# A change to a kernel

A Trainium2 kernel in Tile for eight cores. Each change is traced through the code before it is run; then its result is given, and at the end why.

## The inputs

From the reference program:

~~~python
kernel_name = 'mk_adj_preln_d1_adj_256_281715'
_drawn_inputs = setup_float32
def setup_float32(seed: int = 0):
    np.random.seed(seed)
    _w = jnp.asarray
    def _rec_inputs():
        import jax
        import jax.numpy as jnp
        _gk = jax.random.key(0)
        x = -0.0005207 + 1.001 * jax.random.normal(jax.random.fold_in(_gk, 1), (8192, 256), jnp.float32)
        _a = jax.random.bernoulli(jax.random.fold_in(_gk, 2), 0.00195312, (8192, 8192))
        _a = jnp.logical_or(_a, jnp.eye(8192, dtype=bool))
        _af = _a.astype(jnp.float32)
        adj = _af
        return x, adj
    x, adj = _rec_inputs()
    def _L0_gnn_setup():
        import jax, jax.numpy as jnp
        import numpy as np
        N = 8192
        F = 256
        NEG_INF = -9000000000000000.0
        ALPHA = 0.2
        THRESH = 1e-06
        key = jax.random.key(0)
        k1, k2, k3, k4 = jax.random.split(key, 4)
        x = jax.random.normal(k1, (N, F), jnp.float32)
        h0 = jax.random.normal(k2, (N, F), jnp.float32)
        limit = float(np.sqrt(6.0 / (2 * F + 1)) * 1.414)
        a = jax.random.uniform(k3, (2 * F, 1), jnp.float32, -limit, limit)
        temp = jnp.zeros((5,), jnp.float32)
        adj = jax.random.bernoulli(k4, 0.005, (N, N)).astype(jnp.float32)
        adj = jnp.maximum(adj, jnp.eye(N, dtype=jnp.float32))
        return {'x': x, 'h0': h0, 'a': a, 'temp': temp, 'adj': adj, 'l': 1}
    _L0_gnn_all = _L0_gnn_setup()
    _L0_gnn_in = {k: v for k, v in _L0_gnn_all.items() if k in ('h0', 'a', 'temp', )}
    del _L0_gnn_all
    return {
        "x": x,
        "adj": adj,
        "L0_gnn_h0": _L0_gnn_in["h0"],
        "L0_gnn_a": _L0_gnn_in["a"],
        "L0_gnn_temp": _L0_gnn_in["temp"],
    }
def setup_float32(seed=0):
    import zlib
    import numpy as np
    out = dict(_drawn_inputs(seed))
    spreads = {'L0_gnn_temp': (0.0, 0.8)}
    factors = {}
    for name, (base, spread) in spreads.items():
        noise = np.random.default_rng([zlib.crc32(name.encode()), seed]).standard_normal(out[name].shape)
        drawn = base * np.exp(spread * noise) if base else spread * noise
        out[name] = jnp.asarray(drawn.astype(out[name].dtype))
    for name, factor in factors.items():
        out[name] = (out[name] * factor).astype(out[name].dtype)
    return out
def setup_inputs():
    return {k: jnp.asarray(v).astype(jnp.bfloat16) for k, v in setup_float32(0).items()}
~~~

## The kernel

This version passes the check below.

~~~python
import math
import concourse.tile as tile
from concourse import bass, mybir
F32 = mybir.dt.float32
BF = mybir.dt.bfloat16
I16 = mybir.dt.int16
I32 = mybir.dt.int32
A = mybir.AluOpType
AF = mybir.ActivationFunctionType
AX = mybir.AxisListType
P = 128
F = 256
T = 8
R = 8
C = 64
HW = 258
EPS = 1e-5
THRESH = 1e-6
CLAMP = 20.0
LSC = -53.0 * math.log(2.0)
ND = 4
NSTEP = 8
def input_shard_spec():
    rows = ("core_a", "core_b", "hbm")
    return {
        "x": (rows, None),
        "adj": (rows, None),
        "L0_gnn_h0": (rows, None),
    }
def kernel(tc: tile.TileContext, ins: dict, outs: list) -> None:
    nc = tc.nc
    x, adj, h0, a_in, temp = (
        ins["x"], ins["adj"], ins["L0_gnn_h0"], ins["L0_gnn_a"], ins["L0_gnn_temp"])
    out = outs[0]
    groups = [list(range(8))]
    E = mybir.EngineType
    with tc.manual_schedule(engines={E.PE, E.Activation, E.DVE}), tc.sbuf_pool(name="wp", bufs=1) as wp, tc.sbuf_pool(name="cp", bufs=1) as cp, \
            tc.sbuf_pool(name="hp", bufs=1) as hp:
        W = [wp.tile([P, 8, T * P], BF, name=f"W{s}") for s in range(NSTEP)]
        rbc = cp.tile([P, T * P], BF, name="rbc")
        ident = cp.tile([P, P], F32, name="ident")
        identb = cp.tile([P, P], BF, name="identb")
        halfb = cp.tile([P, 2], BF, name="halfb")
        pack = cp.tile([P, 16], BF, name="pack")
        avec = cp.tile([P, C], F32, name="avec")
        bvec = cp.tile([P, C], F32, name="bvec")
        msgf = cp.tile([P, T * HW // 2], F32, name="msgf")
        coe = cp.tile([P, 8], F32, name="coe")
        kk = cp.tile([P, 8], F32, name="kk")
        inv = cp.tile([P, T], F32, name="inv")
        rs = cp.tile([P, T], F32, name="rs")
        cst = cp.tile([P, 4], F32, name="cst")
        kr = cp.tile([P, T], F32, name="kr")
        msg = msgf[:].bitcast(BF)
        hv = msg.rearrange("p (t d) -> p t d", d=HW)
        hallf = hp.tile([P, R, T * HW // 2], F32, name="hallf")
        hall = hallf[:].bitcast(BF)
        def hslice(c):
            return hall[:, c // T, (c % T) * HW:(c % T) * HW + 257]
        def chunk_f32(q):
            return hallf[:, 2 * q:2 * q + 2, :].rearrange("p a b -> p (a b)").rearrange("p (r f) -> p r f", r=R)
        natd_cm = tc.sbuf_pool(name="natd", bufs=6, side="right")
        natd = natd_cm.__enter__()
        with tc.sbuf_pool(name="natp", bufs=4) as natp, \
                tc.psum_pool(name="trp", bufs=3) as trp, tc.psum_pool(name="pkp", bufs=1) as pkp:
            def pkslot():
                return pkp.tile([P, P], F32, name="pk")
            nats = {}
            signed = set()
            def load(t, s):
                pool = natd if t < ND else natp
                n = pool.tile([P, 1024], BF, name="nd" if t < ND else "np")
                nc.sync.dma_start(out=n[:], in_=adj[t * P:(t + 1) * P, s * 1024:(s + 1) * 1024])
                nats[t, s] = n
            def mask(t, s, eng):
                n = nats[t, s]
                if t < ND:
                    nc.vector.tensor_scalar(n[:], n[:], 0.0, 1.9921875, op0=A.is_gt, op1=A.mult)
                elif eng == "act":
                    nc.scalar.activation(n[:], n[:].bitcast(I16), AF.Sign, bias=cst[:, 2:3])
                    signed.add((t, s))
                else:
                    nc.vector.tensor_scalar(n[:], n[:], 0.0, None, op0=A.is_gt)
            with tc.sbuf_pool(name="s0", bufs=1) as s0:
                xs = s0.tile([P, T, F], BF, name="xs")
                xv = x.rearrange("(t p) d -> p t d", p=P)
                nc.sync.dma_start(out=xs[:, 0:4, :], in_=xv[:, 0:4, :])
                nc.sync.dma_start(out=xs[:, 4:8, :], in_=xv[:, 4:8, :])
                abc = s0.tile([P, 2 * F], BF, name="abc")
                nc.scalar.dma_start(out=abc[:], in_=a_in.rearrange("k o -> o k").partition_broadcast(P))
                tb = s0.tile([P, 5], BF, name="tb")
                nc.scalar.dma_start(out=tb[:], in_=temp.rearrange("(o k) -> o k", o=1).partition_broadcast(P))
                for t in range(ND):
                    load(t, 0)
                load(0, 1)
                load(1, 1)
                nc.gpsimd.memset(cst[:, 1:2], EPS)
                dm = s0.tile([P, 2], F32, name="dm")
                nc.scalar.activation(dm[:, 0:1], cst[:, 1:2], AF.Sqrt)
                ones = s0.tile([P, P], F32, name="ones")
                nc.gpsimd.memset(ones[:], 1.0)
                nc.gpsimd.affine_select(out=ident[:], in_=ones[:], compare_op=A.is_equal, fill=0.0,
                                        base=0, pattern=[[-1, P]], channel_multiplier=1)
                nc.gpsimd.tensor_copy(identb[:], ident[:])
                nc.gpsimd.memset(cst[:, 0:1], LSC)
                nc.gpsimd.memset(cst[:, 2:3], -0.5)
                nc.gpsimd.memset(hv[:, :, F:F + 2], 1.0)
                nc.gpsimd.memset(halfb[:], 0.5)
                pv = s0.tile([P, 8, 16], F32, name="pv")
                pk0 = s0.tile([P, 8, 16], F32, name="pk0")
                for k in range(8):
                    nc.gpsimd.memset(pv[:, k, :], float(2 ** k))
                nc.gpsimd.affine_select(out=pk0[:], in_=pv[:], compare_op=A.is_equal, fill=0.0,
                                        base=0, pattern=[[-16, 8], [-1, 16]], channel_multiplier=1)
                st = s0.tile([P, T, 6], F32, name="st")
                mv = s0.tile([P, T, 2], F32, name="mv")
                rstd = s0.tile([P, T], F32, name="rstd")
                nb = s0.tile([P, T], F32, name="nb")
                f1 = s0.tile([P, T], F32, name="f1")
                f2own = s0.tile([P, T], F32, name="f2own")
                junk = [s0.tile([P, F], F32, name=f"junk{k}") for k in range(4)]
                def stats(hf):
                    ts = slice(4 * hf, 4 * hf + 4)
                    for t in range(4 * hf, 4 * hf + 4):
                        nc.vector.bn_stats(st[:, t, :], xs[:, t, :])
                    for t in range(4 * hf, 4 * hf + 4):
                        nc.vector.bn_aggr(mv[:, t, :], st[:, t, :])
                    nc.scalar.activation(rstd[:, ts], mv[:, ts, 1], AF.Sqrt, bias=cst[:, 1:2])
                    nc.vector.reciprocal(rstd[:, ts], rstd[:, ts])
                    nc.vector.scalar_tensor_tensor(out=nb[:, ts], in0=mv[:, ts, 0], scalar=-1.0, in1=rstd[:, ts],
                                                   op0=A.mult, op1=A.mult)
                def act_h(t):
                    nc.scalar.activation(hv[:, t, 0:F], xs[:, t, :], AF.Relu, bias=nb[:, t:t + 1], scale=rstd[:, t:t + 1])
                def dve_h(t):
                    nc.vector.tensor_scalar(hv[:, t, 0:F], xs[:, t, :], rstd[:, t:t + 1], nb[:, t:t + 1], op0=A.mult, op1=A.add)
                    nc.vector.tensor_scalar(hv[:, t, 0:F], hv[:, t, 0:F], 0.0, None, op0=A.max)
                def dot(t, dst, o):
                    nc.vector.scalar_tensor_tensor(out=junk[t % 4][:], in0=hv[:, t, 0:F], scalar=1.0, in1=abc[:, o:o + F],
                                                   op0=A.mult, op1=A.mult, accum_out=dst[:, t:t + 1])
                warm = pkslot()
                for k in range(50):
                    nc.tensor.matmul(warm[:], lhsT=identb[:], rhs=identb[:], start=True, stop=True)
                stats(0)
                for t in range(4):
                    act_h(t)
                stats(1)
                for t in (4, 5):
                    act_h(t)
                nc.scalar.activation(dm[:, 1:2], cst[:, 1:2], AF.Exp)
                for t in (0, 1):
                    dot(t, f2own, F)
                for t in (6, 7):
                    dve_h(t)
                for t in (2, 3, 6, 7, 4, 5):
                    dot(t, f2own, F)
                f2tp = pkslot()
                nc.tensor.transpose(f2tp[0:8, :], f2own[:], ident[:])
                f2t = s0.tile([8, P], F32, name="f2t")
                nc.vector.tensor_copy(f2t[:], f2tp[0:8, :])
                f2all = s0.tile([C, P], F32, name="f2all")
                warm = pkslot()
                for k in range(44):
                    nc.tensor.matmul(warm[:], lhsT=identb[:], rhs=identb[:], start=True, stop=True)
                with tc.collective(replica_groups=groups, shared_outs=[hallf[:], f2all[:]], sems=2) as cc:
                    i1 = cc.remote_dma_broadcast_einops(f2all[:], f2t[:], remote_sem=cc.sems[1], repeat="R t p -> S (R t) p")
                    i0 = cc.remote_dma_broadcast_einops(hallf[:], msgf[:], remote_sem=cc.sems[0], repeat="R p f -> S p R f")
                    cc.wait_inc(cc.sems[1], i1, acquire=[f2all[:]])
                    cc.wait_inc(cc.sems[0], i0, acquire=[hallf[:]])
                for t in range(T):
                    dot(t, f1, 0)
                f1c = s0.tile([P, T], F32, name="f1c")
                nc.vector.tensor_scalar(f1c[:], f1[:], 0.8, CLAMP, op0=A.mult, op1=A.min)
                nc.vector.tensor_scalar(f1c[:], f1c[:], -CLAMP, None, op0=A.max)
                for hf in range(2):
                    psf = trp.tile([P, 512], F32, name="tr")
                    for t in range(4):
                        tt = hf * 4 + t
                        nc.tensor.matmul(psf[:, t * P:(t + 1) * P], lhsT=f1c[:, tt:tt + 1].to_broadcast([P, P]), rhs=ident[:],
                                         start=True, stop=True)
                    nc.scalar.activation(rbc[:, hf * 512:(hf + 1) * 512], psf[:], AF.Exp)
                e = s0.tile([P, 5], F32, name="e")
                nc.scalar.activation(e[:], tb[:], AF.Exp, scale=-1.0)
                with nc.allow_low_precision("exact powers of two"):
                    nc.vector.tensor_reduce(out=pack[:], in_=pk0[:].rearrange("p k n -> p n k"), axis=AX.X, op=A.add)
                for t in range(ND):
                    mask(t, 0, "dve")
                f2p = pkslot()
                nc.tensor.transpose(f2p[:, 0:C], f2all[:], ident[0:C, 0:C])
                nc.scalar.activation(avec[:], f2p[:, 0:C], AF.Exp, bias=cst[:, 0:1])
                nc.scalar.activation(bvec[:], f2p[:, 0:C], AF.Exp, bias=cst[:, 0:1], scale=0.2)
                nc.vector.tensor_scalar(e[:], e[:], 1.0, None, op0=A.add)
                nc.vector.reciprocal(coe[:, 0:5], e[:])
                om = s0.tile([P, 5], F32, name="om")
                nc.vector.tensor_scalar(om[:], coe[:, 0:5], -1.0, 1.0, op0=A.mult, op1=A.add)
                nc.vector.tensor_copy(kk[:, 0:1], om[:, 2:3])
                nc.vector.tensor_tensor(kk[:, 1:2], om[:, 1:2], coe[:, 0:1], op=A.mult)
                nc.vector.tensor_tensor(kk[:, 2:3], om[:, 1:2], om[:, 0:1], op=A.mult)
                nc.vector.tensor_scalar(kk[:, 3:4], coe[:, 3:4], -1.0, None, op0=A.mult)
            with tc.sbuf_pool(name="w2p", bufs=6) as w2p, tc.sbuf_pool(name="pkip", bufs=3) as pkip, \
                    tc.psum_pool(name="accp", bufs=ND) as accp:
                pkis = {}
                mbp_box = [None]
                def pack_piece(t, s):
                    if s == 0:
                        pkis[t] = (mbp_box[0] if t == 7 else pkip).tile([P, C, 16], I16, name="pki")
                    n = nats.pop((t, s))
                    pk = pkslot() if t < T - 1 else accp.tile([P, 512], F32, name="acc")[:, 0:P]
                    for c in range(8):
                        nc.tensor.matmul(pk[:, c * 16:(c + 1) * 16], lhsT=n[:, c * P:(c + 1) * P], rhs=pack[:],
                                         start=True, stop=True)
                    dst = pkis[t][:, s * 8:(s + 1) * 8, :]
                    src = pk[:, 0:P].rearrange("p (c k) -> p c k", k=16)
                    if (t, s) in signed:
                        nc.scalar.activation(dst, src, AF.Copy, scale=0.5, bias=127.5)
                    else:
                        nc.scalar.copy(dst, src)
                def square(t, s, eng):
                    w2 = w2p.tile([P, 8, P], BF, name="w2")
                    w = W[s][:, :, t * P:(t + 1) * P]
                    if eng == "act":
                        nc.scalar.activation(w2[:], w, AF.Square)
                    else:
                        nc.gpsimd.tensor_tensor(w2[:], w, w, op=A.mult)
                    return w2
                def l1(t, s, acc):
                    for c in range(8):
                        nc.tensor.matmul(acc[:, 0:257], lhsT=W[s][:, c, t * P:(t + 1) * P], rhs=hslice(s * 8 + c),
                                         start=(s == 0 and c == 0), stop=(s == NSTEP - 1 and c == 7))
                def norms(t, acs):
                    n = len(acs)
                    ts = slice(t, t + n)
                    for k in range(n):
                        nc.vector.reciprocal(inv[:, t + k:t + k + 1], acs[k][:, 256:257])
                    for k in range(n):
                        nc.vector.scalar_tensor_tensor(out=rs[:, t + k:t + k + 1], in0=acs[k][:, 257:258], scalar=inv[:, t + k:t + k + 1],
                                                       in1=inv[:, t + k:t + k + 1], op0=A.mult, op1=A.mult)
                    nc.vector.tensor_scalar(kr[:, ts], rs[:, ts], -1.0, kk[:, 0:1], op0=A.mult, op1=A.add)
                def scaled(t, acc):
                    tmp = mbp_box[0].tile([P, 2 * F], F32, name="tmp", bufs=2)
                    nc.scalar.activation(tmp[:, 0:F], acc[:, 0:F], AF.Copy, scale=inv[:, t:t + 1])
                    return tmp
                def epilogue(t, tmp):
                    ft, cl = tmp[:, 0:F], tmp[:, F:2 * F]
                    nc.vector.scalar_tensor_tensor(out=ft, in0=hv[:, t, 0:F], scalar=kr[:, t:t + 1], in1=ft,
                                                   op0=A.mult, op1=A.add)
                    nc.vector.tensor_scalar(cl, ft, THRESH, -THRESH, op0=A.min, op1=A.max)
                    nc.gpsimd.tensor_tensor(hv[:, t, 0:F], ft, cl, op=A.subtract)
                def sqmm(s, w2, acc):
                    for c in range(8):
                        nc.tensor.matmul(acc[:, 257:258], lhsT=w2[:, c, :], rhs=halfb[:, 0:1], start=False,
                                         stop=(s == NSTEP - 1 and c == 7), skip_group_check=True)
                accs = [accp.tile([P, 512], F32, name="acc") for _ in range(ND)]
                nextload = [(t, s) for s in range(1, NSTEP) for t in range(ND)][2:]
                prev = None
                plist = [[(t, s) for t in (4, 5, 6)] for s in range(NSTEP)] + [[]]
                for ts in plist[0]:
                    load(*ts)
                for ts in plist[0]:
                    mask(*ts, "act")
                for s in range(NSTEP):
                    for ts in plist[s + 1]:
                        load(*ts)
                    for c in range(8):
                        cc_ = s * 8 + c
                        nc.vector.tensor_scalar(W[s][:, c, :], rbc[:], avec[:, cc_:cc_ + 1], bvec[:, cc_:cc_ + 1],
                                                op0=A.mult, op1=A.max)
                    trs = []
                    def direct(t):
                        n = nats.pop((t, s))
                        tr = trp.tile([P, 1024], BF, name="tr")
                        for c in range(8):
                            nc.tensor.transpose(tr[:, c * P:(c + 1) * P], n[:, c * P:(c + 1) * P], identb[:])
                        trs.append(tr)
                        if nextload:
                            load(*nextload.pop(0))
                    def apply(t):
                        w = W[s][:].bitcast(I32)[:, :, t * 64:(t + 1) * 64]
                        nc.vector.tensor_tensor(w, trs[t][:].bitcast(I32).rearrange("p (c i) -> p c i", i=64), w, op=A.bitwise_and)
                        if s + 1 < NSTEP:
                            mask(t, s + 1, "dve")
                    pk_q = list(plist[s])
                    mk_q = list(plist[s + 1])
                    def one_pack():
                        if pk_q:
                            pack_piece(*pk_q.pop(0))
                        if mk_q:
                            mask(*mk_q.pop(0), "act")
                    direct(0)
                    direct(1)
                    direct(2)
                    if s > 0:
                        l1(0, s - 1, accs[0])
                        l1(1, s - 1, accs[1])
                    one_pack()
                    apply(0)
                    direct(3)
                    one_pack()
                    if s > 0:
                        l1(2, s - 1, accs[2])
                    one_pack()
                    if s > 0:
                        l1(3, s - 1, accs[3])
                        for t in range(ND):
                            sqmm(s - 1, prev[t], accs[t])
                    for t in range(1, ND):
                        apply(t)
                    prev = [square(t, s, "act" if t % 2 else "pool") for t in range(ND)]
                natd_cm.__exit__(None, None, None)
                mbp_cm = tc.sbuf_pool(name="mbp", bufs=1, side="right")
                mbp = mbp_cm.__enter__()
                mbp_box[0] = mbp
                def unpack_mult(t, b):
                    if b % 2 == 0:
                        mbs[0] = mbp.tile([P, 32, P], I16, name="mb")
                        for k in range(8):
                            nc.vector.tensor_scalar(mbs[0][:, :, k * 16:(k + 1) * 16], pkis[t][:, b * 16:(b + 2) * 16, :], 1 << k, None,
                                                    op0=A.bitwise_and)
                    for g in range(2):
                        w = W[2 * b + g][:, :, t * P:(t + 1) * P]
                        o = (b % 2) * 16 + g * 8
                        nc.vector.tensor_tensor(w, mbs[0][:, o:o + 8, :], w, op=A.mult)
                mbs = [None]
                steps = [(t, b) for t in range(ND, T) for b in range(4)]
                pieces = {}
                for k in range(NSTEP):
                    pieces[k + 1] = (7, k)
                w2q = {}
                accq = {}
                def produce(n):
                    t, b = steps[n]
                    unpack_mult(t, b)
                    w2q[n] = [square(t, 2 * b, "act"), square(t, 2 * b + 1, "pool" if t < T - 1 else "act")]
                def squares_mm(n):
                    t, b = steps[n]
                    for k, w2 in enumerate(w2q.pop(n)):
                        sqmm(2 * b + k, w2, accq[t])
                produce(0)
                for t in range(ND):
                    l1(t, NSTEP - 1, accs[t])
                produce(1)
                for t in range(ND):
                    sqmm(NSTEP - 1, prev[t], accs[t])
                for n, (t, b) in enumerate(steps):
                    if n in pieces:
                        load(*pieces[n])
                    if b == 0:
                        accq[t] = trp.tile([P, 512], F32, name="tr")
                    for s in (2 * b, 2 * b + 1):
                        l1(t, s, accq[t])
                    if n > 0:
                        squares_mm(n - 1)
                    if n - 1 in pieces:
                        pack_piece(*pieces[n - 1])
                    if t == ND:
                        if b == 0:
                            norms(0, accs)
                        if b in (1, 2):
                            for k in (0, 1):
                                epilogue(2 * b - 2 + k, tmps[k])
                        if b < 2:
                            tmps = [scaled(tt, accs[tt]) for tt in (2 * b, 2 * b + 1)]
                    else:
                        if b == 0:
                            norms(t - 1, [accq[t - 1]])
                            accq[t - 1, "tmp"] = scaled(t - 1, accq[t - 1])
                        if b == 1:
                            epilogue(t - 1, accq[t - 1, "tmp"])
                    if n + 2 < len(steps):
                        produce(n + 2)
                    if n in pieces:
                        mask(*pieces[n], "dve")
                    if t == T - 1 and b == 0:
                        with tc.collective(replica_groups=groups, shared_outs=[chunk_f32(0)], sems=1) as cc:
                            i0 = cc.remote_dma_broadcast_einops(chunk_f32(0), msgf[:, 0:HW], remote_sem=cc.sems[0],
                                                                repeat="R p f -> S p R f")
                            cc.wait_inc(cc.sems[0], i0, acquire=[chunk_f32(0)])
                squares_mm(len(steps) - 1)
                norms(T - 1, [accq[T - 1]])
                accq[T - 1, "tmp"] = scaled(T - 1, accq[T - 1])
                epilogue(T - 1, accq[T - 1, "tmp"])
        mbp_cm.__exit__(None, None, None)
        with tc.sbuf_pool(name="s2", bufs=1) as s2, tc.sbuf_pool(name="s2b", bufs=2) as s2b, \
                tc.sbuf_pool(name="s3", bufs=2) as s3, tc.psum_pool(name="ac2", bufs=1) as ac2:
            xo = s2.tile([P, T, F], BF, name="xo")
            nc.scalar.dma_start(out=xo[:], in_=x.rearrange("(t p) d -> p t d", p=P))
            h0s = s2.tile([P, T, F], BF, name="h0s")
            nc.scalar.dma_start(out=h0s[:], in_=h0.rearrange("(t p) d -> p t d", p=P))
            rest = hallf[:, 2:8, :]
            with tc.collective(replica_groups=groups, shared_outs=[rest], sems=3) as cc:
                incs = []
                for q in range(1, 4):
                    incs.append(cc.remote_dma_broadcast_einops(chunk_f32(q), msgf[:, q * HW:(q + 1) * HW], remote_sem=cc.sems[q - 1],
                                                               repeat="R p f -> S p R f"))
                for q in range(1, 4):
                    cc.wait_inc(cc.sems[q - 1], incs[q - 1], acquire=[chunk_f32(q)])
            outown = s2.tile([P, T, F // 2], F32, name="outown")
            gg = s2.tile([P, T], F32, name="gg")
            al = s2.tile([P, T], F32, name="al")
            nc.vector.tensor_scalar(gg[:], rs[:], coe[:, 1:2], kk[:, 1:2], op0=A.mult, op1=A.add)
            nc.vector.tensor_scalar(al[:], gg[:], kk[:, 3:4], coe[:, 1:2], op0=A.mult, op1=A.add)
            nc.vector.tensor_tensor(al[:], al[:], inv[:], op=A.mult)
            be = s2.tile([P, T, F], F32, name="be")
            def feat(c):
                r, t = c // T, c % T
                q = t // 2
                v = hall[:, 2 * q:2 * q + 2, :].rearrange("p a b -> p (a b)")
                o = (r * 2 + t % 2) * HW
                return v[:, o:o + F]
            def l2(acc, t, q, first, last):
                cs = [r * T + 2 * q + j for r in range(R) for j in range(2)]
                for n, c in enumerate(cs):
                    nc.tensor.matmul(acc[:, 0:F], lhsT=W[c // 8][:, c % 8, t * P:(t + 1) * P], rhs=feat(c),
                                     start=(first and n == 0), stop=(last and n == 15))
            def fin(acc, t):
                nc.vector.scalar_tensor_tensor(out=outown[:, t, :].bitcast(BF), in0=acc[:, 0:F], scalar=al[:, t:t + 1], in1=be[:, t, :],
                                               op0=A.mult, op1=A.add)
            def prep(t):
                nc.vector.scalar_tensor_tensor(out=be[:, t, :], in0=h0s[:, t, :], scalar=kk[:, 2:3], in1=xo[:, t, :], op0=A.mult, op1=A.add)
                nc.vector.scalar_tensor_tensor(out=be[:, t, :], in0=hv[:, t, 0:F], scalar=gg[:, t:t + 1], in1=be[:, t, :], op0=A.mult, op1=A.add)
            def send(t0, n):
                ob = s3.tile([P, R, n * F // 2], F32, name="ob")
                with tc.collective(replica_groups=groups, shared_outs=[ob[:]], sems=1) as cc:
                    i0 = cc.remote_dma_broadcast_einops(ob[:], outown[:, t0:t0 + n, :].rearrange("p t d -> p (t d)"),
                                                        remote_sem=cc.sems[0], repeat="R p f -> S p R f")
                    cc.wait_inc(cc.sems[0], i0, acquire=[ob[:]])
                ov = out.rearrange("(r t p) d -> p r t d", p=P, t=T)
                for j in range(n):
                    eng = nc.sync if (t0 + j) % 2 == 0 else nc.scalar
                    eng.dma_start(out=ov[:, :, t0 + j, :], in_=ob[:, :, j * F // 2:(j + 1) * F // 2].bitcast(BF))
            for t in range(T):
                prep(t)
            acc4 = [ac2.tile([P, 512], F32, name=f"a{t}") for t in range(4)]
            for q in range(4):
                for t in range(4):
                    l2(acc4[t], t, q, q == 0, q == 3)
            for t in range(4):
                fin(acc4[t], t)
            send(0, 2)
            send(2, 2)
            for t in range(4, T):
                acc = ac2.tile([P, 512], F32, name=f"a{t}")
                for q in range(4):
                    l2(acc, t, q, q == 0, q == 3)
                fin(acc, t)
                send(t, 1)
~~~

## The check

Each version is built for the chip and then run in the instruction-level simulator with its race detector on. The run must end, and the outputs must be finite and agree with the reference within bounds. A version can fail by a data race, a semaphore race, a deadlock, NaN or inf, wrong values, a read of memory that it has not written, or a refusal by the build. The simulator fills memory that was never written with NaN and refuses most reads of bytes that still belong to an earlier tile. Tile gives a tile its slot at its first write; tiles of one tag take their slots in the order in which the code first writes them, while other ready work may be reordered; a deadlock over slots is found when the kernel is built.

## Change 1, to the kernel above

~~~diff
--- before.py
+++ after.py
@@ -18,7 +18,7 @@
 THRESH = 1e-6
 CLAMP = 20.0
 LSC = -53.0 * math.log(2.0)
-ND = 4
+ND = 5
 NSTEP = 8
 def input_shard_spec():
     rows = ("core_a", "core_b", "hbm")
@@ -59,10 +59,10 @@
             return hall[:, c // T, (c % T) * HW:(c % T) * HW + 257]
         def chunk_f32(q):
             return hallf[:, 2 * q:2 * q + 2, :].rearrange("p a b -> p (a b)").rearrange("p (r f) -> p r f", r=R)
-        natd_cm = tc.sbuf_pool(name="natd", bufs=6, side="right")
+        natd_cm = tc.sbuf_pool(name="natd", bufs=7, side="right")
         natd = natd_cm.__enter__()
-        with tc.sbuf_pool(name="natp", bufs=4) as natp, \
-                tc.psum_pool(name="trp", bufs=3) as trp, tc.psum_pool(name="pkp", bufs=1) as pkp:
+        with tc.sbuf_pool(name="natp", bufs=3) as natp, \
+                tc.psum_pool(name="trp", bufs=2) as trp, tc.psum_pool(name="pkp", bufs=1) as pkp:
             def pkslot():
                 return pkp.tile([P, P], F32, name="pk")
             nats = {}
@@ -196,7 +196,7 @@
                 nc.vector.tensor_tensor(kk[:, 1:2], om[:, 1:2], coe[:, 0:1], op=A.mult)
                 nc.vector.tensor_tensor(kk[:, 2:3], om[:, 1:2], om[:, 0:1], op=A.mult)
                 nc.vector.tensor_scalar(kk[:, 3:4], coe[:, 3:4], -1.0, None, op0=A.mult)
-            with tc.sbuf_pool(name="w2p", bufs=6) as w2p, tc.sbuf_pool(name="pkip", bufs=3) as pkip, \
+            with tc.sbuf_pool(name="w2p", bufs=7) as w2p, tc.sbuf_pool(name="pkip", bufs=2) as pkip, \
                     tc.psum_pool(name="accp", bufs=ND) as accp:
                 pkis = {}
                 mbp_box = [None]
@@ -252,7 +252,7 @@
                 accs = [accp.tile([P, 512], F32, name="acc") for _ in range(ND)]
                 nextload = [(t, s) for s in range(1, NSTEP) for t in range(ND)][2:]
                 prev = None
-                plist = [[(t, s) for t in (4, 5, 6)] for s in range(NSTEP)] + [[]]
+                plist = [[(t, s) for t in (5, 6)] for s in range(NSTEP)] + [[]]
                 for ts in plist[0]:
                     load(*ts)
                 for ts in plist[0]:
@@ -285,25 +285,29 @@
                             pack_piece(*pk_q.pop(0))
                         if mk_q:
                             mask(*mk_q.pop(0), "act")
+                    def back(t):
+                        if s > 0:
+                            l1(t, s - 1, accs[t])
                     direct(0)
                     direct(1)
+                    back(0)
+                    one_pack()
+                    back(1)
+                    apply(0)
                     direct(2)
-                    if s > 0:
-                        l1(0, s - 1, accs[0])
-                        l1(1, s - 1, accs[1])
-                    one_pack()
-                    apply(0)
+                    back(2)
+                    apply(1)
                     direct(3)
                     one_pack()
+                    apply(2)
+                    direct(4)
+                    back(3)
+                    back(4)
                     if s > 0:
-                        l1(2, s - 1, accs[2])
-                    one_pack()
-                    if s > 0:
-                        l1(3, s - 1, accs[3])
                         for t in range(ND):
                             sqmm(s - 1, prev[t], accs[t])
-                    for t in range(1, ND):
-                        apply(t)
+                    apply(3)
+                    apply(4)
                     prev = [square(t, s, "act" if t % 2 else "pool") for t in range(ND)]
                 natd_cm.__exit__(None, None, None)
                 mbp_cm = tc.sbuf_pool(name="mbp", bufs=1, side="right")
@@ -340,6 +344,7 @@
                 produce(1)
                 for t in range(ND):
                     sqmm(NSTEP - 1, prev[t], accs[t])
+                tmps = []
                 for n, (t, b) in enumerate(steps):
                     if n in pieces:
                         load(*pieces[n])
@@ -351,24 +356,22 @@
                         squares_mm(n - 1)
                     if n - 1 in pieces:
                         pack_piece(*pieces[n - 1])
+                    if n in pieces:
+                        mask(*pieces[n], "dve")
+                    if n + 2 < len(steps):
+                        produce(n + 2)
                     if t == ND:
                         if b == 0:
                             norms(0, accs)
-                        if b in (1, 2):
-                            for k in (0, 1):
-                                epilogue(2 * b - 2 + k, tmps[k])
-                        if b < 2:
-                            tmps = [scaled(tt, accs[tt]) for tt in (2 * b, 2 * b + 1)]
+                        for k, tmp in tmps:
+                            epilogue(k, tmp)
+                        tmps = [(tt, scaled(tt, accs[tt])) for tt in (2 * b, 2 * b + 1) if tt < ND]
                     else:
                         if b == 0:
                             norms(t - 1, [accq[t - 1]])
                             accq[t - 1, "tmp"] = scaled(t - 1, accq[t - 1])
                         if b == 1:
                             epilogue(t - 1, accq[t - 1, "tmp"])
-                    if n + 2 < len(steps):
-                        produce(n + 2)
-                    if n in pieces:
-                        mask(*pieces[n], "dve")
                     if t == T - 1 and b == 0:
                         with tc.collective(replica_groups=groups, shared_outs=[chunk_f32(0)], sems=1) as cc:
                             i0 = cc.remote_dma_broadcast_einops(chunk_f32(0), msgf[:, 0:HW], remote_sem=cc.sems[0],
~~~

### Trace

1. The hunks in order.
 - `ND = 5`: five direct row tiles, and five `acc` tiles. Packed tiles become 5, 6 and 7, so `steps` shrinks to `range(5, 8)` × 4 = 12.
 - `natd` goes 6→7, `natp` 4→3, `trp` 3→2 (PSUM).
 - `w2p` goes 6→7, `pkip` 3→2, `accp` to 5 banks.
 - `plist` carries (5,s) and (6,s).
 - The s loop is reordered: `back(t)` wraps `l1`; `direct`, `apply` and two `one_pack` calls are interleaved.
 - `tmps = []` is added before the steps.
 - In the steps, `mask(*pieces[n])` and `produce(n + 2)` move ahead of `norms`, `epilogue` and `scaled`; `tmps` becomes a list of (index, tile) pairs.

2. PSUM. A `tr` tile is [P,1024] BF, 2048 bytes, one bank; a `pk` tile is padded to a bank; an `acc` tile is 2048 bytes. The sum is 2 + 1 + 5 = 8 banks, and the Trainium skill's PSUM page gives 8 banks. It fits exactly. The later `ac2` pool opens after these pools have closed and is unchanged.

3. SBUF. `natd` + `natp` was 6 + 4 = 10 tiles of 2048 bytes and is now 7 + 3 = 10. `w2p` + `pkip` was 6 + 3 = 9 tiles of 2048 bytes and is now 7 + 2 = 9. `mbp` holds `mb` 8192, two `tmp` of 2048 and `pki` 2048, 14336 bytes in all, which equals the 7 × 2048 that `natd` vacates. There is no growth.

4. Does `trp` with two slots stall for ever? In one trip `direct(0)` and `direct(1)` fill both. `apply(0)` precedes `direct(2)`, `apply(1)` precedes `direct(3)`, and `apply(2)` precedes `direct(4)`. `apply(3)` and `apply(4)` precede the next trip's `direct(0)` and `direct(1)`. Each third `tr` has its releasing reader earlier in the code. `trs[t]` is appended in order 0..4, so the index matches. After the loop, `accq[5]`, `accq[6]` and `accq[7]` share the two slots; `accq[7]` is made at n = 8, after `scaled(5, ...)` at n = 4. No cycle.

5. Are `natd` tiles loaded before they are masked? The first loads are (0..4,0), (0,1), (1,1): seven. `nextload` starts at (2,1). In s = 0, `direct(0)` loads (2,1), `direct(1)` (3,1), `direct(2)` (4,1), `direct(3)` (0,2), `direct(4)` (1,2). `apply(0)` masks (0,1), `apply(1)` (1,1), `apply(2)` (2,1), `apply(4)` (4,1): all are in `nats`. A middle trip shifts the same by one s. The list has 33 entries against 40 `direct` calls and is guarded by `if nextload`. Closed.

6. `natp` with three slots. (5,0) and (6,0) occupy two; s = 0 loads (5,1) into the third, and (6,1) waits for `pack_piece(5,0)`. That pack follows only `direct(0)`, `direct(1)` on PE, whose inputs were loaded earlier; its mask was issued before the loop. `mask(6,1)` on ACT comes in the second `one_pack`, after the first pack. Two `one_pack` calls per trip drain both two-entry queues. No cycle.

7. `w2p`. Five `prev` tiles plus `produce(0)` take seven. `produce(1)` needs two more, which `sqmm(NSTEP - 1, prev[t], ...)` releases; PE reaches that after `l1(t, 7)`, and nothing there needs `produce(1)`. Later, after `squares_mm(n - 1)`, steps n, n+1 and n+2 hold six tiles. It fits.

8. `accs` and `tmps`. At n = 0 `norms(0, accs)` handles five, and 0 and 1 are scaled; n = 1 finishes those and scales 2 and 3; n = 2 finishes those and scales only 4 (`tt < ND`); n = 3 finishes 4 and makes none. `tmp` with two buffers suffices. `pack_piece(7,0)` at n = 2 takes a sixth `acc`, and `scaled(0, ...)` at n = 0 has freed one. Closed.

9. With 12 steps, are the pieces of tile 7 packed before they are unpacked? `pieces[k + 1] = (7, k)`, so piece (7,k) is loaded and masked at n = k+1, and packed by `pack_piece(*pieces[n - 1])` at n = k+2. This schedule did not change. The steps did: n = 0..3 is t = 5, 4..7 is t = 6, 8..11 is t = 7.
 - `produce(8)`, (7,0), runs at n = 6. For even b the code reads `pkis[t][:, b * 16:(b + 2) * 16, :]`, chunks 0..31, pieces s = 0..3, packed at n = 2..5. Good.
 - `produce(9)`, (7,1), reuses `mb`.
 - `produce(10)`, (7,2), runs at n = 8 and reads chunks 32..63, pieces s = 4..7, packed at n = 6, 7, 8 and 9.

10. Order within n = 8: `load(7,7)`; `l1`; `squares_mm(7)`; `pack_piece(*pieces[7])`, which is (7,6) and writes chunks 48..55; `mask(7,7)`; `produce(10)`. The writer of chunks 56..63, `dst = pkis[t][:, s * 8:(s + 1) * 8, :]` with s = 7, is in `pack_piece(*pieces[8])` at n = 9, a full step later. Could another statement write those chunks first? `pki` for t = 7 is allocated in `mbp` at s = 0 with no memset, and only `pack_piece` writes it. None does.

11. Could scheduling rescue it? The reader is `nc.vector.tensor_scalar(mbs[0]..., 1 << k, ...)` on DVE, which the code keeps in manual order, and the later ACT copy is traced afterwards, so it becomes a write after that read. The read therefore always meets bytes of the `pki` tile that no instruction has written under that tile. In the older order with 16 steps, `produce(14)` ran at n = 12, three steps after the pack at n = 9, so the constant offset in `pieces` was safe there.

12. Remaining places. The chunk 0 collective at t = 7, b = 0 follows `l1(7, 0)` and `l1(7, 1)`, the last layer-one readers of `hallf[:, 0:2, :]`; `epilogue` for tiles 0 and 1 was issued at n = 1. For `sqmm`, `start=False` on column 257 follows `l1`'s `start` in the same bank, as the PSUM page's rule on `first_mm` requires. No second fault.

13. Weighing: space, banks and slot cycles close. Step 10's read of `pkis[7][:, 56:64, :]` before its write holds on every schedule and on all cores. It precedes any effect on output values, since the simulator should object to the unwritten or previous-tile bytes at that DVE instruction. The forecast is a failure by an unwritten read.

Verdict before the run: it reads memory that it has not written, or goes out of bounds (chance of passing: 3 in 100).

### Result

The version read memory that it had not written, or went out of bounds.

~~~text
concourse.bass_interp.WorkerFailure: Worker process crashed during simulation: 1 (exit code 1), 2 (exit code 1), 3 (exit code 1), 4 (exit code 1), 5 (exit code 1), 6 (exit code 1), 7 (exit code 1), 8 (exit code 1)
Worker 1 raised RuntimeError: Attempt to read data for sbuf tensor pki_2055 (id: 165) accessed memory that's potentially conflicting with
- nd_1393 (line 72, id: 128)
(The other workers' errors are in this exception's `raised`, and on stderr.)
~~~

## Trying a fix

Steps 10 and 11 found it: `pki_2055` is tile 7's `pki`, and `nd_1393` a `natd` tile whose bytes it inherits. `produce(10)` must follow (7,7)'s pack. Moving every piece one step earlier supplies that and keeps the earlier unpacking for all tiles.

~~~diff
--- before.py
+++ after.py
@@ -328,5 +328,5 @@
                 pieces = {}
                 for k in range(NSTEP):
-                    pieces[k + 1] = (7, k)
+                    pieces[k] = (7, k)
                 w2q = {}
                 accq = {}
~~~

Piece (7,7) is now masked at n = 7 and packed at n = 8, where `pack_piece` stands before `produce(10)`; pieces 0 to 3 are packed by n = 4, before `produce(8)` at n = 6. The new risk is the sixth `acc`, now taken at n = 1: `scaled(0, ...)` at n = 0 frees it without needing that pack. No space is added. A value or race fault hidden by the early stop remains possible. Chance of passing: 88 in 100.

The patched version passed the check.

The pass confirms that packing (7,7) at n = 8, ahead of `produce(10)`, removes the unwritten read; the patched version was not run on a chip. The patch cures the fault. Only piece (7,7) had to move; the patch moves all eight. It gives up one step between `scaled(0, ...)` and the sixth `acc`, and leaves no whole step between the last pack and its reader. No other printed place needs mending.

## Why change 1 failed

The deciding rule is the check's: most reads of bytes that still belong to an earlier tile are refused, this DVE read among them. Before the change, `ND = 4` gave 16 steps, and tile 7 began at n = 12. Its second-half unpack, `produce(14)`, followed the last pack at n = 9 by three steps, so the fixed offset in `pieces` was safe.

A chip would be harmed: the code itself orders the read first, so stale adjacency bytes would become mask bits for tile 7 (not run).

The trace in hindsight. The forecast was right, and for the reported cause. Steps 9 and 10 decided it, and their dates recount correctly. Step 11's comparison with the 16-step order also holds. Step 3's overlay, 14336 bytes of `mbp` on 7 × 2048 of `natd`, is borne out by the `nd` tile in the message. The patched version's pass supports the counts of banks and of `trp`, `natp` and `w2p` slots, and the handling of the `tmps` list, for the simulator only. The pass showed no second fault.

To carry over. When a change shortens a software-pipelined step list, recompute for each tile fed by a fixed-offset table the step of its last write against the step of the look-ahead read, here `pieces` against `produce(n + 2)`.
